# A change to a kernel

A Trainium2 kernel in raw Bass. Each change is traced through the code before it is run; then its result is given, and at the end why.

## The inputs

From the reference program:

~~~python
kernel_name = 'mk_gps_d2_gnn_r8_1495c2'
~~~

The reference program's inputs, by name, type and shape:

~~~text
x: float32 [6250, 256]
src: int32 [200000]
dst: int32 [200000]
edge_type_8: int32 [200000]
node_type_4: int32 [6250]
L0_gnn_k_linears: float32 [4, 256, 256]
L0_gnn_q_linears: float32 [4, 256, 256]
L0_gnn_v_linears: float32 [4, 256, 256]
L0_gnn_a_linears: float32 [4, 256, 256]
L0_gnn_relation_att: float32 [8, 4, 64, 64]
L0_gnn_relation_msg: float32 [8, 4, 64, 64]
L0_gnn_relation_pri: float32 [8, 4]
L0_gnn_skip: float32 [4]
L0_mix_Wqkv: float32 [1536, 256]
L0_mix_Wout: float32 [256, 512]
L0_mix_bout: float32 [256]
L0_ffn_attention_mask: float32 [8, 1, 1, 512]
L0_ffn_wr: float32 [256, 1]
L0_ffn_br: float32 [1]
L0_ffn_w1: float32 [256, 1024]
L0_ffn_b1: float32 [1024]
L0_ffn_w2: float32 [1024, 256]
L0_ffn_b2: float32 [256]
L1_gnn_W1: float32 [256, 64]
L1_gnn_b1: float32 [64]
L1_gnn_g1: float32 [64]
L1_gnn_be1: float32 [64]
L1_gnn_W2: float32 [64, 2]
L1_gnn_b2: float32 [2]
L1_gnn_g2: float32 [2]
L1_gnn_be2: float32 [2]
L1_gnn_Wd: float32 [2, 256]
L1_gnn_bd: float32 [256]
L1_mix_w_norm1: float32 [256]
L1_mix_w_qkv: float32 [256, 768]
L1_mix_w_out: float32 [256, 256]
L1_mix_b_out: float32 [256]
L1_mix_w_norm2: float32 [256]
L1_ffn_Wr: float32 [256, 8]
L1_ffn_br: float32 [8]
L1_ffn_W1: float32 [8, 256, 256]
L1_ffn_b1: float32 [8, 256]
L1_ffn_g1: float32 [8, 256]
L1_ffn_be1: float32 [8, 256]
L1_ffn_m1: float32 [8, 256]
L1_ffn_v1: float32 [8, 256]
L1_ffn_W2: float32 [8, 256, 256]
L1_ffn_b2: float32 [8, 256]
L1_ffn_g2: float32 [8, 256]
L1_ffn_be2: float32 [8, 256]
L1_ffn_m2: float32 [8, 256]
L1_ffn_v2: float32 [8, 256]
L1_ffn_Wo: float32 [8, 256, 256]
L1_ffn_bo: float32 [8, 256]
~~~

## The kernel

This version passes the check below. Parts that the changes do not touch are left out, as marked.

~~~python
from contextlib import ExitStack
import numpy as np
import concourse.bass as bass
# ... lines 4 to 9 stand in the diff
AX = mybir.AxisListType
P = 128
N = 6250
D = 256
E = 200000
NT = 50
NP = NT * P
NB = 50
BW = 126
RB = 13
T = RB * P
G = 8
GROUPS = 208
FULL = E // P
REST = E - FULL * P
NEG = -1.0e30
R, H, DK = 8, 4, 64
C_CNT, C_LAST, C_M, C_EX, C_V = 0, 1, 2, 6, 10
CW = C_V + D
NS = 52
# ... lines 30 to 36 left out
        self.eng, self.sem, self.n, self.base = eng, sem, 0, 0
    def done(self, ins):
        ins.then_inc(self.sem, 1)
        self.n += 1
        return ins
    def settle(self):
        self.eng.wait_ge(self.sem, self.base + self.n)
    def link(self, ins):
        self.done(ins)
        self.settle()
    def enter(self, i, per):
        self.outer, self.per = self.n, per
# ... lines 49 to 54 left out
def wait_after(eng, sems, i, s, back=0, per=1, less=0):
    j = s - back
    count = (i + j // len(sems) + 1) * per - less
    if not (isinstance(count, int) and count <= 0):
        eng.wait_ge(sems[j % len(sems)], count)
def wait_count(eng, sem, count):
    if not (isinstance(count, int) and count <= 0):
        eng.wait_ge(sem, count)
def in_turns(eng, groups, slots, parts, peeled=1):
# ... lines 64 to 77 left out
def index_tables(nc, sem, bank, c, dram, src, dst, etype, ntype):
    with ExitStack() as ctx:
        def sbt(name, shape, dt=F32):
            return ctx.enter_context(nc.sbuf_tensor(name, shape, dt))
        raw = sbt("raw_edges", [P, 4, RB, P], I32)
# ... lines 83 to 93 left out
        first = sbt("first_step", [P, NB])
        shift = sbt("tile_less_step", [P, NB])
        delta = sbt("delta", [P, 2, NB - 1])
        chosen = sbt("chosen", [P, RB, NB - 1])
# ... lines 98 to 100 left out
        slot_i = sbt("carry_slot_i", [P, 1], I32)
        tile_f = sbt("tile_f", [P, RB])
        tile_i = sbt("tile_i", [P, RB], I32)
        blk = sbt("blk", [P, RB])
        blk_i = sbt("blk_i", [P, RB], I32)
        st = sbt("step_rows", [P, RB, 5, P])
        rel = sbt("rel", [P, RB, P])
        inb = sbt("inb", [P, RB, P])
        rels = sbt("rels", [P, RB, P])
        mask = sbt("mask_s", [P, RB, P + 1])
        key = sbt("key", [P, RB])
# ... lines 112 to 117 stand in the diff
        tiles_i, tiles, first_tile = sbt("tiles_i", [P, 4], I32), sbt("tiles", [P, 4]), sbt("first_tile", [P, 4])
        base, fifty = sbt("base", [P, 4]), sbt("fifty", [P, 1])
        node, at = sbt("node_no", [P, NT]), sbt("at", [P, NT])
        at_i, at_of = sbt("at_i", [P, 3, NT], I32), sbt("at_of", [P, 2, NT])
        kind_f, kind_i = sbt("kind_f", [1, NS]), sbt("kind_i", [1, NS], I32)
        valid, order_f, order_i = sbt("valid", [P, NS]), sbt("order_f", [P, 2, NS]), sbt("order_i", [P, 2, NS], I32)
        place_hot = st[:].rearrange("p b c j -> p (b c j)")[:, 0:NT * P].rearrange("p (t n) -> p t n", n=P)
        tile_hot = cols[:].rearrange("p k c g -> p (k c g)")[:, 0:NT * NS].rearrange("p (t n) -> p t n", n=NS)
        types_cleared, types_in, tri_made, types_counted, types_spread, placed, sorted_, order_ready = (
            sem(x) for x in ("types_cleared", "types_in", "tri_made", "types_counted", "types_spread", "nodes_placed",
                             "nodes_sorted", "order_ready"))
        loaded, filled, dve, tabled, counted, spread = (sem(x) for x in (
# ... lines 130 to 136 stand in the diff
        def _(sp):
            sp.wait_ge(types_cleared, 1)
            sp.dma_start(types_i[0:N // NT, :], ntype.rearrange("(p t) -> p t", t=NT)).then_inc(types_in, 16)
            sp.wait_ge(filled, 3)
            for n, (a, off) in enumerate(((dst, 0), (dst, 1), (src, 0), (etype, 0))):
                sp.dma_start(raw[:, n, 0:12, :], a[off:off + 12 * P * P].rearrange("(b p j) -> p b j", p=P, j=P)).then_inc(loaded, 16)
                rows = FULL - 12 * P
                sp.dma_start(raw[0:rows, n, 12, :],
                             a[off + 12 * P * P:off + FULL * P].rearrange("(p j) -> p j", j=P)).then_inc(loaded, 16)
                sp.dma_start(raw[rows:rows + 1, n, 12, 0:REST - off],
                             a[FULL * P + off:E].rearrange("(a j) -> a j", a=1)).then_inc(loaded, 16)
            last = dst[0:FULL * P].rearrange("(t j) -> t j", j=P)[:, P - 1:P]
            sp.dma_start(prev_i[1:P, 0:1], last[0:P - 1, :], allow_slow_non_contiguous=True).then_inc(loaded, 16)
            for b in range(1, RB):
                rows = min(P, FULL - (b * P - 1))
                sp.dma_start(prev_i[0:rows, b:b + 1], last[b * P - 1:b * P - 1 + rows, :],
                             allow_slow_non_contiguous=True).then_inc(loaded, 16)
            sp.wait_ge(written, 1)
            sp.dma_start(dram["tile_rows"].rearrange("(b p) n -> p b n", p=P),
                         tab[:].rearrange("p b c j -> p b (c j)")).then_inc(tabled, 16)
# ... lines 157 to 165 left out
            sp.dma_start(dram["keys"].rearrange("(b p) -> p b", p=P), key[:], allow_slow_non_contiguous=True).then_inc(stored, 16)
            sp.dma_start(dram["blocks"].rearrange("(b p) -> p b", p=P), blk_i[:], allow_slow_non_contiguous=True).then_inc(stored, 16)
            sp.wait_ge(copied, RB)
            sp.dma_start(dram["cols"].rearrange("p k c g -> p (k c g)"),
# ... lines 170 to 176 stand in the diff
            v.memset(types_i[:], 9).then_inc(types_cleared, 1)
            v.memset(raw[:, 0:2, :, :], N).then_inc(filled, 1)
            v.memset(raw[:, 2:4, :, :], 0).then_inc(filled, 1)
            v.memset(prev_i[:], -1).then_inc(filled, 1)
            v.wait_ge(types_in, 16)
            v.wait_ge(c["ready"], c["n"])
            ch.done(v.tensor_scalar(fifty[:], c["pcol"][:], float(NT), 1.0, ALU.mult, ALU.add))
            ch.link(v.tensor_copy(types[:], types_i[:]))
            ch.done(v.tensor_scalar(node[:], c["iota"][:, 0:NT], fifty[:], None, ALU.add))
# ... lines 186 to 190 left out
                ch.done(v.tensor_tensor_scan(rank[:, n, :], is_type[:, n, :], c["zero"][:, 0:NT], 0.0, ALU.add, ALU.add))
# ... lines 192 to 197 left out
            ch.link(v.tensor_tensor_scan(first_tile[:], tiles[:], c["zero"][:, 0:4], 0.0, ALU.add, ALU.add))
            ch.link(v.tensor_tensor(first_tile[:], first_tile[:], tiles[:], ALU.subtract))
            ch.done(v.tensor_scalar(kind_f[:], c["iota"][0:1, 0:NS], first_tile[0:1, 1:2], None, ALU.is_ge))
            ch.link(v.scalar_tensor_tensor(base[:], first_tile[:], float(P), bank[4][:, 0:4], ALU.mult, ALU.add))
            ch.done(v.scalar_tensor_tensor(kind_f[:], c["iota"][0:1, 0:NS], first_tile[0:1, 2:3], kind_f[:], ALU.is_ge, ALU.add))
            ch.link(v.tensor_tensor(rank[:], rank[:], base[:].unsqueeze(2).broadcast_to([P, 4, NT]), ALU.add))
            ch.done(v.scalar_tensor_tensor(kind_f[:], c["iota"][0:1, 0:NS], first_tile[0:1, 3:4], kind_f[:], ALU.is_ge, ALU.add))
# ... lines 205 to 212 left out
            ch.done(v.tensor_tensor(tile_hot, c["iota"][:, 0:NS].unsqueeze(1).broadcast_to([P, NT, NS]),
                                    at_of[:, 1, :].unsqueeze(2).broadcast_to([P, NT, NS]), ALU.is_equal))
            ch.done(v.tensor_tensor(place_hot, c["iota"][:].unsqueeze(1).broadcast_to([P, NT, P]),
                                    at_of[:, 0, :].unsqueeze(2).broadcast_to([P, NT, P]), ALU.is_equal))
            ch.settle()
            v.tensor_tensor(tile_hot, tile_hot, node[:].unsqueeze(2).broadcast_to([P, NT, NS]), ALU.mult).then_inc(placed, 1)
# ... lines 219 to 230 left out
            ch.done(v.tensor_scalar(edge_of[:], c["iota"][:, 0:NB - 1].unsqueeze(1).broadcast_to([P, RB, NB - 1]),
                                    float(BW), float(BW), ALU.mult, ALU.add))
# ... lines 233 to 248 left out
            ch.link(v.tensor_tensor_scan(first[:], wide[:], c["zero"][:, 0:NB], 0.0, ALU.add, ALU.add))
# ... lines 250 to 272 left out
            v.tensor_copy(tile_i[:], tile_f[:]).then_inc(ready, 1)
            ch.done(v.tensor_copy(slot_i[:], c["pcol"][:]))
# ... lines 275 to 298 left out
            ch.link(v.scalar_tensor_tensor(key[:], st[:, :, 0, 0], 1.0, cin[:], ALU.add, ALU.mult))
            v.tensor_scalar(key[:], key[:], -1.0, None, ALU.add).then_inc(inblock, 1)
            for b in range(RB):
                v.wait_ge(turned, b + 1)
                k0, k1 = b * P // G, (b + 1) * P // G
                for x in range(5):
                    o = (ends if x % 2 else cols)[:, k0:k1, x // 2, :]
                    if x < 2:
                        o = o.bitcast(I32)
                    ch.done(v.tensor_copy(o, bank[2 * (b % 2) + x // 4][:, (x % 4) * P:(x % 4 + 1) * P]
# ... lines 309 to 314 stand in the diff
            g.affine_select(out=tri[:], in_=c["ones"][:], compare_op=ALU.is_gt, fill=0.0, base=0, pattern=[[1, P]],
                            channel_multiplier=-1).then_inc(tri_made, 1)
            g.wait_ge(ready, 1)
            g.wait_ge(sorted_, 1)
            g.wait_ge(tabled, 16)
            for b in range(RB):
                g.indirect_dma_start(out=st[:, b, :, :].rearrange("p c j -> p (c j)"), out_offset=None,
                                     in_=dram["tile_rows"],
                                     in_offset=bass.IndirectOffsetOnAxis(ap=tile_i[:, b:b + 1].bitcast(U32), axis=0)
                                     ).then_inc(gathered, 16)
        @block.tensor
        def _(t):
            t.wait_ge(c["ready"], c["n"])
# ... lines 328 to 330 left out
            t.matmul(bank[4][:, 4:8], c["ones"][:], of_type[:], start=True, stop=True).then_inc(types_spread, 1)
            t.wait_ge(placed, 1)
# ... lines 333 to 336 left out
            t.matmul(bank[0][:, 0:NB], c["ones"][:], later[:], start=True, stop=True).then_inc(spread, 1)
            t.wait_ge(gathered, 16 * RB)
            t.wait_ge(inblock, 1)
            for b in range(RB):
# ... lines 341 to 344 left out
                ins.then_inc(turned, 1)
def constants(nc, sb, sem):
    ident = sb("ident", [P, P])
    iota_i = sb("iota_i", [P, P], I32)
    iota = sb("iota", [P, P])
    pcol_i = sb("pcol_i", [P, 1], I32)
    pcol = sb("pcol", [P, 1])
    tile_no_i = sb("tile_no_i", [P, RB], I32)
    tile_no = sb("tile_no", [P, RB])
    ones = sb("ones", [P, P])
    zero = sb("zero", [P, 512])
    made, ready = sem("iotas_made"), sem("constants_ready")
    with nc.Block() as block:
        @block.gpsimd
        def _(g):
            g.memset(ident[:], 0.0).then_inc(made, 1)
            g.iota(iota_i[:], pattern=[[1, P]], base=0, channel_multiplier=0).then_inc(made, 1)
            g.iota(pcol_i[:], pattern=[[0, 1]], base=0, channel_multiplier=1).then_inc(made, 1)
            g.iota(tile_no_i[:], pattern=[[P, RB]], base=0, channel_multiplier=1).then_inc(made, 1)
            g.wait_ge(made, 4)
            g.affine_select(out=ident[:], in_=ident[:], compare_op=ALU.not_equal, fill=1.0, base=0,
                            pattern=[[-1, P]], channel_multiplier=1).then_inc(ready, 1)
        @block.vector
        def _(v):
            v.wait_ge(made, 4)
            v.tensor_copy(iota[:], iota_i[:]).then_inc(ready, 1)
            v.tensor_copy(pcol[:], pcol_i[:]).then_inc(ready, 1)
            v.tensor_copy(tile_no[:], tile_no_i[:]).then_inc(ready, 1)
            v.memset(ones[:], 1.0).then_inc(ready, 1)
            v.memset(zero[:], 0.0).then_inc(ready, 1)
    return dict(ident=ident, iota=iota, pcol=pcol, tile_no=tile_no, ones=ones, zero=zero, ready=ready, n=6)
LT = 5
def layernorm_turned(nc, sem, name, bank, c, x_dram, xt, xn_dram=None):
    with ExitStack() as ctx:
        def sbt(nm, shape, dt=F32):
            return ctx.enter_context(nc.sbuf_tensor(f"{name}_{nm}", shape, dt))
        def pair(nm):
            return [sem(f"{name}_{nm}{s}") for s in range(2)]
        groups = NT // LT
# ... lines 384 to 390 left out
        x_in, stats_made, var_ready, sd_ready, rs_ready, xn_ready, turned, taken, stored = (
# ... lines 392 to 394 left out
        block = ctx.enter_context(nc.Block())
        rows = x_dram.rearrange("(g t p) d -> g p t d", p=P, t=LT)
        @block.sync
        def _(sp):
            with sp.Fori(0, groups // 2) as i:
                for s in range(2):
                    sp.wait_ge(xn_ready[s], i * LT)
                    sp.dma_start(x[:, s], rows[bass.ds(i * 2 + s, 1)].rearrange("g p t d -> (g p) t d")
                                 ).then_inc(x_in[s], 16)
# ... lines 404 to 447 left out
        def _(a):
            a.wait_ge(eps_ready, 1)
            with a.Fori(0, groups // 2) as i:
                for s in range(2):
                    a.wait_ge(var_ready[s], i * LT + LT)
                    a.wait_ge(rs_ready[s], i)
                    a.activation(sd[:, s, :], mv[:, s, :, 1], ACT.Sqrt, bias=eps[:]).then_inc(sd_ready[s], 1)
# ... lines 455 to 470 left out
        def sbt(nm, shape, dt=F32):
            return ctx.enter_context(nc.sbuf_tensor(f"nt_{nm}", shape, dt))
        def sems(*names):
            return (sem(f"nt_{n}") for n in names)
# ... lines 475 to 499 left out
        order_in, w_in, wm_in, zeroed, w_turned, w_made, wm_turned, wo_turned, wm_ready = sems(
            "order_in", "w_in", "wm_in", "zeroed", "w_turned", "w_made", "wm_turned", "wo_turned", "wm_ready")
        eps_ready, stats_made, var_ready, sd_ready, inverted, rs_ready, xn_ready, x_turned, xt_taken = sems(
            "eps_ready", "stats_made", "var_ready", "sd_ready", "inverted", "rs_ready", "xn_ready", "x_turned", "xt_taken")
        picked, q_made, q_taken, kv_made, kv_taken, table_made, low_taken, high_taken = sems(
            "picked", "q_made", "q_taken", "kv_made", "kv_taken", "table_made", "low_taken", "high_taken")
        projected, halves_taken, squared, ss_ready, sdm_ready, paired, roots, normed, summed = sems(
            "projected", "halves_taken", "squared", "ss_ready", "sdm_ready", "paired", "roots", "normed", "summed")
# ... lines 508 to 512 left out
        q_stored, stored = ([sem(f"nt_{n}{s}") for s in range(2)] for n in ("q_stored", "stored"))
        LOADS = 6 + 1 + 8
        block = ctx.enter_context(nc.Block())
# ... lines 516 to 691 left out
            v.tensor_copy(rsm[:, 0, 0:2], c["ones"][:, 0:2]).then_inc(dots_ready, 1)
            v.wait_ge(m2_made, 1)
            ch.link(v.tensor_copy(m2[:], psum[:, 0:4, 0:D]))
            v.tensor_copy(rsm[:, 1, 0:2], c["ones"][:, 0:2]).then_inc(m2_ready, 1)
# ... lines 696 to 826 left out
SLOTS = 4
# ... lines 828 to 840 left out
    CHUNK = 16
    with ExitStack() as ctx:
        def sbt(nm, shape, dt=F32):
            return ctx.enter_context(nc.sbuf_tensor(f"ae_{nm}", shape, dt))
        def slots(nm):
            return [sem(f"ae_{nm}{s}") for s in range(SLOTS)]
# ... lines 847 to 860 left out
        blocks = step_sums[0:1].rearrange("p m n -> p (m n)")[:, 0:T // 2].bitcast(I32)
        packed_f = step_sums[0:1].rearrange("p m n -> p (m n)")[:, T // 2:T // 2 + T // G]
        packed = sbt("packed", [1, T // G], I32)
        less_p = sbt("less_partition", [P, 1])
        q_in, blocks_in, cleared, place_ready = (sem(f"ae_{n}") for n in ("q_in", "blocks_in", "cleared", "place_ready"))
        pack_chain, packed_ready = sem("ae_pack_chain"), sem("ae_packed_ready")
        rows_in, loaded, gathered, node_hot, expanded, scored, turned = (
            slots(n) for n in ("rows_in", "loaded", "gathered", "node_hot", "expanded", "scored", "turned"))
        maxed, back, exps, weighted, edge_hot, marked = (
            slots(n) for n in ("maxed", "back", "exps", "weighted", "edge_hot", "marked"))
# ... lines 871 to 876 left out
        block = ctx.enter_context(nc.Block())
# ... lines 878 to 888 left out
            def rows(i):
                for s in range(SLOTS):
                    k = i * SLOTS + s
                    wait_count(sp, expanded[s], i)
                    sp.dma_start(oht[:, s, :], dram["rel_rows"][bass.ds(k * G, G)].rearrange("g n -> (g n)")
                                 .unsqueeze(0).broadcast_to([P, G * P])).then_inc(rows_in[s], 16)
                    wait_count(sp, weighted[s], i * 2)
                    sp.dma_start(mk[:, s, :], dram["mask"][bass.ds(k * G, G)].rearrange("g h n -> (g h) n")
                                 ).then_inc(loaded[s], 16)
# ... lines 898 to 988 left out
            v.tensor_scalar(less_p[:], c["pcol"][:], -1.0, None, ALU.mult).then_inc(place_ready, 1)
# ... lines 990 to 1063 left out
            def look_up(i, s):
                at[:] = [t.snap(x) for x in blocks_of(t, packed, i * SLOTS + s)]
# ... lines 1066 to 1105 left out
        def sbt(nm, shape, dt=F32):
            return ctx.enter_context(nc.sbuf_tensor(f"mc_{nm}", shape, dt))
        row = sbt("row", [P, CW])
# ... lines 1109 to 1115 left out
        dab, ab, add = sbt("dab", [P, 2, H]), sbt("ab", [P, 2, H]), sbt("add", [P, CW])
        zrow = sbt("zrow", [NP - NB * BW, CW])
        (rows_in, keys_in, zeroed, zstored, dve, indexed, node_in, merged, scattered, tri_made) = (
            sem(f"mc_{n}") for n in ("rows_in", "keys_in", "zeroed", "zstored", "dve", "indexed", "node_in", "merged",
                                     "scattered", "tri_made"))
        m_ready, m_turned, mt_ready, m_spread, dw_ready, w_ready, scaled, added, dab_ready, ab_ready = (
            sem(f"mc_{n}") for n in ("m_ready", "m_turned", "mt_ready", "m_spread", "dw_ready", "w_ready", "scaled",
                                     "added", "dab_ready", "ab_ready"))
        gate = sem("mc_gate")
        block = ctx.enter_context(nc.Block())
# ... lines 1126 to 1211 left out
        def _(a):
            with a.Fori(0, RB) as b:
                a.wait_ge(dw_ready, b + 1)
                a.activation(w[:], dw[:], ACT.Exp).then_inc(w_ready, 1)
                a.wait_ge(dab_ready, b * 2 + 2)
                a.activation(ab[:], dab[:], ACT.Exp).then_inc(ab_ready, 1)
# ... lines 1218 to 1231 left out
        def sbt(nm, shape, dt=F32):
            return ctx.enter_context(nc.sbuf_tensor(f"aa_{nm}", shape, dt))
        def sems(*names):
            return (sem(f"aa_{n}") for n in names)
        S = 8
# ... lines 1237 to 1241 left out
        rows = sbt("rows", [P, S, CW])
# ... lines 1243 to 1249 left out
        order_in, w_in, sg_ready, wa_ready, agg_ready, turned, aggt_ready, made, out_ready, zeroed = sems(
            "order_in", "w_in", "sg_ready", "wa_ready", "agg_ready", "turned", "aggt_ready", "made", "out_ready", "zeroed")
        bounded, inverted, biased, cnt_in, sd_ready, dinv_ready = sems(
            "bounded", "inverted", "biased", "cnt_in", "sd_ready", "dinv_ready")
        rows_in, xr_in, xs_in, stored = ([sem(f"aa_{n}{s}") for s in range(S)] for n in ("rows_in", "xr_in", "xs_in", "stored"))
        block = ctx.enter_context(nc.Block())
# ... lines 1256 to 1295 left out
        def _(a):
            a.wait_ge(w_in, 64)
            a.activation(sg[:], skip[:], ACT.Sigmoid).then_inc(sg_ready, 1)
            for j in range(NS):
                a.wait_ge(turned, j + 1)
                wait_count(a, made, j - S + 1)
                a.activation(aggt[:, j % S].rearrange("p c n -> p (c n)"), bank[j % 4][:, 0:D], ACT.Copy).then_inc(aggt_ready, 1)
            a.wait_ge(cnt_in, 16)
            a.activation(dinv[:], cnt[:], ACT.Sqrt, bias=c["ones"][:, 0:1]).then_inc(sd_ready, 1)
# ... lines 1305 to 1375 left out
    PER = 6
    with ExitStack() as ctx:
        def sbt(nm, shape, dt=F32):
            return ctx.enter_context(nc.sbuf_tensor(f"rf_{nm}", shape, dt))
        def sems(*names):
            return (sem(f"rf_{n}") for n in names)
# ... lines 1382 to 1550 left out
            def evict(k):
                v.wait_ge(y_made, k + 1)
                v.tensor_tensor(y[:, k, :], bank[4 + k % 2][:, 0:D], b2[:], ALU.add).then_inc(y_taken, 1)
# ... lines 1554 to 1584 left out
HID = 64
# ... lines 1586 to 1596 left out
        def sbt(nm, shape, dt=F32):
            return ctx.enter_context(nc.sbuf_tensor(f"lp_{nm}", shape, dt))
# ... lines 1599 to 1620 left out
        def _(sp):
            sp.dma_start(wf[:], w1.rearrange("(c p) n -> p c n", p=P)).then_inc(w_in, 16)
            def load(i, s):
                wait_after(sp, xn_ready, i, s, 2, per=LT)
                sp.dma_start(x[:, s], rows[i * 2 + s]).then_inc(x_in[s], 16)
            spelled_out(groups, 2, ((0, load),))
# ... lines 1627 to 1729 left out
        def sbt(nm, shape, dt=F32):
            return ctx.enter_context(nc.sbuf_tensor(f"g1_{nm}", shape, dt))
        def sems(*names):
            return (sem(f"g1_{n}") for n in names)
        def slots(nm):
            return [sem(f"g1_{nm}{s}") for s in range(S)]
# ... lines 1736 to 2035 left out
        def sbt(nm, shape, dt=F32):
            return ctx.enter_context(nc.sbuf_tensor(f"{name}_{nm}", shape, dt))
        def sems(*names):
            return (sem(f"{name}_{n}") for n in names)
# ... lines 2040 to 2050 left out
        def _(sp):
            if not on_chip:
                sp.dma_start(h[:], sums_in.rearrange("(t p) n -> p t n", p=P)).then_inc(w_in, 16)
                sp.dma_start(o[:], own.rearrange("(t p) n -> p t n", p=P)).then_inc(w_in, 16)
            for n, x in enumerate(w):
                sp.dma_start(vec[:, n, :], x.unsqueeze(0).broadcast_to([P, W])).then_inc(w_in, 16)
            if w_next is not None:
                sp.dma_start(wnx[:].rearrange("p a b -> p (a b)"),
                             w_next.rearrange("a b -> (a b)").unsqueeze(0).broadcast_to([P, W * 2])).then_inc(w_in, 16)
        @block.gpsimd
        def _(g):
            g.iota(node[:], pattern=[[P, NT]], base=0, channel_multiplier=1).then_inc(iota_made, 1)
        @block.tensor
        def _(t):
            for n in range(2):
                t.wait_ge(part_ready, n + 1)
                t.matmul(bank[0][:, 0:W], c["ones"][:], part[:], start=True, stop=True).then_inc(mean_made, 1)
        @block.scalar
        def _(a):
            a.wait_ge(var_ready, 1)
            a.activation(sd[:], part[:], ACT.Sqrt, bias=eps[:]).then_inc(sd_ready, 1)
# ... lines 2072 to 2110 left out
def layernorm_with_graph(nc, sem, name, bank, c, r_dram, zn, w_graph, xt, x_out):
    with ExitStack() as ctx:
        def sbt(nm, shape, dt=F32):
            return ctx.enter_context(nc.sbuf_tensor(f"{name}_{nm}", shape, dt))
# ... lines 2115 to 2133 left out
        def _(sp):
            for n in range(2):
                sp.dma_start(vec[:, n, :], w_graph[n].unsqueeze(0).broadcast_to([P, D])).then_inc(w_in, 16)
            def load(i, s):
                k = i * 2 + s
                wait_after(sp, xn_ready, i, s, 3, per=LT)
                wait_count(sp, stored[k % 3], k // 3 * 16)
                sp.dma_start(x[:, k % 3], rows[k]).then_inc(x_in[k % 3], 16)
            spelled_out(groups, 2, ((0, load),))
        @block.gpsimd
        def _(g):
            def store(i, s):
                k = i * 2 + s
                g.wait_ge(added[k % 3], (k // 3 + 1) * 2 * LT)
                g.dma_start(out[k], x[:, k % 3]).then_inc(stored[k % 3], 16)
            spelled_out(groups, 2, ((0, store),))
            for s in range(3):
                g.wait_ge(stored[s], (groups - s + 2) // 3 * 16)
        @block.vector
        def _(v):
# ... lines 2154 to 2172 left out
            def normalise(i, s):
# ... lines 2174 to 2177 left out
                wait_after(v, turned, i, s, 2)
                for n in range(LT):
                    v.tensor_scalar(xn[:, s, n, :], x[:, k % 3, n, :], mv[:, s, n, 0:1], rs[:, s, n:n + 1],
                                    ALU.subtract, ALU.mult).then_inc(xn_ready[s], 1)
# ... lines 2182 to 2185 left out
        def _(a):
            a.wait_ge(eps_ready, 1)
            def root(i, s):
                wait_after(a, var_ready, i, s, per=LT)
                wait_after(a, rs_ready, i, s, 2)
                a.activation(sd[:, s, :], mv[:, s, :, 1], ACT.Sqrt, bias=eps[:]).then_inc(sd_ready[s], 1)
            def take(i, s):
                wait_after(a, turned, i, s)
                first = (i * 2 + s) * LT * P
                for cc in range(2):
                    for n in range(3):
                        w = min(2, LT - 2 * n)
                        a.activation(xt[:, cc, first + 2 * n * P:first + (2 * n + w) * P].rearrange("p (t n) -> p t n", n=P),
                                     bank[3 * s + n][:, 0:w * D].rearrange("p (t c n) -> p t c n", c=2, n=P)[:, :, cc, :],
                                     ACT.Copy).then_inc(taken[s], 1)
            spelled_out(groups, 2, ((0, root), (-2, take)))
        @block.tensor
        def _(t):
            def turn(i, s):
                wait_after(t, taken, i, s, 2, per=6)
                for n in range(LT):
                    wait_after(t, xn_ready, i, s, per=LT, less=LT - 1 - n)
                    for cc in range(2):
                        ins = t.transpose(bank[3 * s + n // 2][:, (n % 2) * D + cc * P:(n % 2) * D + (cc + 1) * P],
                                          xn[:, s, n, cc * P:(cc + 1) * P], c["ident"][:])
                ins.then_inc(turned[s], 1)
# ... lines 2212 to 2349 stand in the diff
    with ExitStack() as ctx:
        def sbt(nm, shape, dt=F32):
            return ctx.enter_context(nc.sbuf_tensor(f"em_{nm}", shape, dt))
        def sems(*names):
            return (sem(f"em_{n}") for n in names)
# ... lines 2355 to 2365 left out
        w_in, bn_in, dve, eps_ready, root_ready, fac_ready, fac_turned, affine_ready = sems(
            "w_in", "bn_in", "dve", "eps_ready", "root_ready", "fac_ready", "fac_turned", "affine_ready")
        logits_made, logits_biased, logits_turned, logits_taken, centred, exped, x_in_sem, started = sems(
            "logits_made", "logits_biased", "logits_turned", "logits_taken", "centred", "exped", "x_in", "started")
        h1_made, h1_taken, h2_made, h2_taken, y_made, y_added, stored = sems(
# ... lines 2371 to 2373 left out
        rows = x_in.rearrange("(t p) d -> p t d", p=P)
        ROW_LAST = N - (NT - 2) * P
        @block.sync
        def _(sp):
# ... lines 2378 to 2381 left out
            sp.dma_start(br[:], w["br"].unsqueeze(1), allow_slow_non_contiguous=True).then_inc(w_in, 16)
# ... lines 2383 to 2387 left out
            with sp.Fori(0, NI) as i:
                sp.wait_ge(started, i * 2)
                sp.dma_start(x[:], rows[:, bass.ds(i * 2, 2), :]).then_inc(x_in_sem, 16)
        @block.gpsimd
        def _(g):
            with g.Fori(0, NI - 1) as i:
                g.wait_ge(y_added, i * 2 * NE + 2 * NE)
                g.dma_start(out[bass.ds(i * 2 * P, 2 * P), :].rearrange("(t p) d -> p t d", p=P), o[:]).then_inc(stored, 16)
            g.wait_ge(y_added, NI * 2 * NE)
            g.dma_start(out[(NT - 2) * P:N, :], o[0:ROW_LAST, 0, :]).then_inc(stored, 16)
            g.wait_ge(stored, 16 * NI)
# ... lines 2399 to 2448 left out
        def _(a):
# ... lines 2450 to 2460 left out
            with a.Fori(0, NI) as i:
                for e in range(NE + 1):
                    for layer, f, made, taken, read, b, h in ((0, e, h1_made, h1_taken, h2_made, 0, h1),
# ... lines 2464 to 2468 left out
                        for cc in range(2):
                            k = 2 * f + cc
                            ins = a.activation(h[:, f % 2, cc, :], bank[b + f % 2][:, cc * 2 * P:(cc + 1) * 2 * P], ACT.Relu,
                                               bias=affine[:, layer, 1, k:k + 1], scale=affine[:, layer, 0, k:k + 1])
# ... lines 2473 to 2522 left out
def stage(build, nc, *args):
    taken = []
    def sem(name):
        taken.append(nc.alloc_semaphore(name=name))
        return taken[-1]
# ... lines 2528 to 2531 left out
def graph_network(nc, args, out):
    def scratch(name, shape, dt=F32):
        return nc.dram_tensor(name, shape, dt).ap()
# ... lines 2535 to 2538 left out
    dram = dict(
        tile_rows=scratch("tile_rows", (T, 5 * P)), rel_rows=scratch("rel_rows", (T, P)),
        mask=scratch("run_ends", (T, H, P + 1)), keys=scratch("carry_keys", (T,)), blocks=scratch("step_blocks", (T,), I32),
        cols=scratch("edge_columns", (P, T // G, 3, G)), ends=scratch("edge_ends", (P, T // G, 2, G)), table=scratch("edge_table", (R * N, 2 * D)),
# ... lines 2543 to 2549 stand in the diff
    with ExitStack() as ctx:
        def sb(name, shape, dt=F32):
            return ctx.enter_context(nc.sbuf_tensor(name, shape, dt))
        psum = ctx.enter_context(nc.psum_tensor("psum", [P, 8, 512], F32))
# ... lines 2554 to 2557 left out
        zt, zs, zn = (sb(n, [P, NT, 2]) for n in ("zt", "zs", "zn"))
# ... lines 2559 to 2595 left out
~~~

## The check

Each version is built for the chip and then run in the instruction-level simulator with its race detector on. The run must end, and the outputs must be finite and agree with the reference within bounds. A version can fail by a data race, a semaphore race, a deadlock, NaN or inf, wrong values, a read of memory that it has not written, or a refusal by the build. The simulator fills memory that was never written with NaN and refuses most reads of bytes that still belong to an earlier tile. The race detector takes semaphore waits and drains, with what follows from them, as order. Queue order serves between TensorE's matmuls and transposes, except in the row-tile case below; on another engine it does not order a compute instruction's write after an earlier compute instruction's read, whatever the distance. It also counts as data races, when nothing orders them, two engines on one PSUM bank and 32-partition quadrant, reads included; two matmuls from different row tiles of one tiling mode into one bank and quadrant; and two Pool instructions in which different Q7 cores both read or both write the same 16 partitions, the cores being counted from each operand's start partition. A wait on an engine's compute instruction covers its earlier compute instructions. Most reads of SBUF or PSUM bytes last written under another tensor's name are refused, padding included.

## Change 1, to the kernel above

~~~diff
--- before.py
+++ after.py
@@ -4,6 +4,7 @@
 from concourse import mybir
 F32 = mybir.dt.float32
 I32 = mybir.dt.int32
+BF16 = mybir.dt.bfloat16
 U32 = mybir.dt.uint32
 ALU = mybir.AluOpType
 ACT = mybir.ActivationFunctionType
@@ -112,6 +113,7 @@
         cin = sbt("cin", [P, RB])
         cols = sbt("cols_s", [P, T // G, 3, G], F32)
         ends = sbt("ends_s", [P, T // G, 2, G], F32)
+        low = sbt("low", [P, RB, P], BF16)
         types_i, types = sbt("types_i", [P, NT], I32), sbt("types_f", [P, NT])
         is_type, rank = sbt("is_type", [P, 4, NT]), sbt("rank", [P, 4, NT])
         of_type, tri = sbt("of_type", [P, 4]), sbt("earlier", [P, P])
@@ -130,7 +132,7 @@
             "edges_loaded", "edges_filled", "index_chain", "tile_rows_written", "tiles_counted", "tile_counts_spread"))
         ready, gathered, turned, copied, stored = (sem(x) for x in (
             "step_tiles_ready", "step_rows_gathered", "columns_turned", "columns_copied", "tables_stored"))
-        written = sem("tile_rows_ready")
+        written, low_ready = sem("tile_rows_ready"), sem("low_ready")
         inblock = sem("block_columns_ready")
         block = ctx.enter_context(nc.Block())
         @block.sync
@@ -170,7 +172,9 @@
                          cols[:].rearrange("p k c g -> p (k c g)")).then_inc(stored, 16)
             sp.dma_start(dram["ends"].rearrange("p k c g -> p (k c g)"),
                          ends[:].rearrange("p k c g -> p (k c g)")).then_inc(stored, 16)
-            sp.wait_ge(stored, 16 * (8 + RB))
+            sp.wait_ge(low_ready, 1)
+            sp.dma_start(dram["low"].rearrange("(b p) j -> p b j", p=P), low[:]).then_inc(stored, 16)
+            sp.wait_ge(stored, 16 * (9 + RB))
         @block.vector
         def _(v):
             ch = Chain(v, dve)
@@ -309,6 +313,9 @@
                                           .rearrange("p (k g) -> p k g", g=G)))
                 ch.settle()
                 v.tensor_copy(tile_f[:, 0:1], slot[:]).then_inc(copied, 1)
+            ch.link(v.tensor_copy(raw[:, 0], st[:, :, 1, :]))
+            ch.link(v.tensor_scalar(raw[:, 1], raw[:, 0], P - 1, None, ALU.bitwise_and))
+            v.tensor_copy(low[:], raw[:, 1]).then_inc(low_ready, 1)
         @block.gpsimd
         def _(g):
             g.wait_ge(c["ready"], c["n"])
@@ -2212,138 +2219,199 @@
             spelled_out(groups, 2, ((0, turn),))
 def gcn_edges_narrow(nc, sem, psum, bank, c, dram, zt, sums):
     W = 2
-    S = 2
-    groups = -(-(FULL + 1) // (G * S)) * S
+    S = 4
+    ROWS = 8
+    PER = 4
+    COLS = W * NT
+    CHUNK = PER * PER
+    CT = 32
     with ExitStack() as ctx:
         def sbt(nm, shape, dt=F32):
             return ctx.enter_context(nc.sbuf_tensor(f"gn_{nm}", shape, dt))
-        def slots(nm):
-            return [sem(f"gn_{nm}{s}") for s in range(S)]
-        ends = sbt("ends", [P, RB, 2, P])
-        ends_i = sbt("ends_i", [P, RB, 2, P], I32)
-        part_i = sbt("part_i", [P, RB, 2, P], I32)
-        tiles, places = sbt("tiles", [P, RB, 2, P]), sbt("places", [P, RB, 2, P])
-        cols = sbt("cols", [P, 3, T])
-        row = sbt("row", [P, S, G * P])
-        tile_hot = sbt("tile_hot", [P, S, 2, G, NT])
+        def sems(*names):
+            return (sem(f"gn_{n}") for n in names)
+        ends = sbt("ends", [P, GROUPS, 2, G])
+        tile_i, tile = sbt("tile_i", [P, GROUPS, G], I32), sbt("tile", [P, GROUPS, G])
+        zc, rest = sbt("zc", [P, W, NT]), sbt("rest", [P, 2, W, NT])
+        z3 = sbt("z3", [P, 3, W, NT], BF16)
+        row = sbt("row", [P, ROWS, G * P], BF16)
+        hot = sbt("hot", [P, S, G * P], BF16)
+        picked = sbt("picked", [P, S, G, W, NT])
+        pair = sbt("pair", [P, S, G, CT])
         place = sbt("place", [P, S, G, P])
-        picked = sbt("picked", [P, G, NT, W])
-        pair = sbt("pair", [P, G, W])
-        spread = sbt("spread", [P, S, G, NT, W])
-        less_p = sbt("less_partition", [P, 1])
-        ends_in, chain, split, turned, kept, low_stored, less_ready, ready, summed = (
-            sem(f"gn_{n}") for n in ("ends_in", "chain", "split", "turned", "kept", "low_stored", "less_ready", "ready",
-                                     "summed"))
-        row_in, row_hot, tiles_far, tiles_hot, place_hot, looked_up, chosen, paired, spread_made, added = (
-            slots(n) for n in ("row_in", "row_hot", "tiles_far", "tiles_hot", "place_hot", "looked_up", "chosen", "paired",
-                               "spread_made", "added"))
+        out = sbt("out", [P, 2, PER * P])
+        turned = sbt("turned", [P, RB, P])
+        blk_i, blk = sbt("blk_i", [P, RB], I32), sbt("blk", [P, RB])
+        odd_i, odd = sbt("odd_i", [P, 1], I32), sbt("odd", [P, 1])
+        block_hot, of_channel = sbt("block_hot", [P, RB, NB]), sbt("of_channel", [P, RB, W, NB])
+        res, tiles = sbt("res", [W * NB, P]), sbt("tiles", [NT, W, P])
+        ends_in, blocks_in, chain, cleared, tiles_ready, z_ready, channels_ready = sems(
+            "ends_in", "blocks_in", "chain", "cleared", "tiles_ready", "z_ready", "channels_ready")
+        row_hot, looked_up, picks_made, paired, far, placed, scattered, evicted = sems(
+            "row_hot", "looked_up", "picks_made", "paired", "far", "placed", "scattered", "evicted")
+        joined, res_ready, zeroed, res_stored, tiles_in, tiles_turned = sems(
+            "joined", "res_ready", "zeroed", "res_stored", "tiles_in", "tiles_turned")
+        row_in = [sem(f"gn_row_in{s}") for s in range(ROWS)]
+        kept = [sem(f"gn_kept{s}") for s in range(2)]
+        back = sem("gn_back")
         block = ctx.enter_context(nc.Block())
+        EVICTIONS = GROUPS // PER
         @block.sync
         def _(sp):
-            sp.dma_start(ends[:].rearrange("p b c j -> p b (c j)"),
-                         dram["tile_rows"].rearrange("(b p) n -> p b n", p=P)[:, :, 0:2 * P]).then_inc(ends_in, 16)
-            sp.wait_ge(split, 1)
-            sp.dma_start(dram["low"].rearrange("(b p) j -> p b j", p=P), places[:, :, 1, :]).then_inc(low_stored, 16)
-            sp.wait_ge(low_stored, 16)
-            with sp.Fori(0, groups // S) as i:
-                for s in range(S):
-                    sp.wait_ge(looked_up[s], i)
-                    sp.dma_start(row[:, s, :], dram["low"][bass.ds((i * S + s) * G, G)].rearrange("g n -> (g n)")
-                                 .unsqueeze(0).broadcast_to([P, G * P])).then_inc(row_in[s], 16)
+            def rows(k):
+                wait_count(sp, row_hot, k - ROWS + 1)
+                sp.dma_start(row[:, k % ROWS, :], dram["low"][k * G:(k + 1) * G, :].rearrange("g n -> (g n)").unsqueeze(0)
+                             .broadcast_to([P, G * P])).then_inc(row_in[k % ROWS], 16)
+            def keep(m):
+                sp.wait_ge(evicted, m + 1)
+                for n in range(PER):
+                    sp.dma_start(dram["pair_sums"].rearrange("(m k q c) n -> m q c k n", k=PER, q=PER, c=W)[m, n],
+                                 out[CT * n:CT * n + W, m % 2].rearrange("c (k n) -> c k n", k=PER)).then_inc(kept[m % 2], 16)
+            def bring_back(x):
+                for n in range(2):
+                    sp.wait_ge(kept[n], (x + 1) * PER // 2 * PER * 16)
+                sp.dma_start(turned[:, x, :], dram["pair_sums"][x * P:(x + 1) * P, :]).then_inc(back, 16)
+            sp.dma_start(ends[:].rearrange("p k c g -> p (k c g)"), dram["ends"].rearrange("p k c g -> p (k c g)")).then_inc(ends_in, 16)
+            for k in range(ROWS):
+                rows(k)
+            sp.dma_start(blk_i[:], dram["blocks"].rearrange("(x p) -> p x", p=P), allow_slow_non_contiguous=True
+                         ).then_inc(blocks_in, 16)
+            sp.dma_start(dram["narrow"][:, NB * BW:NP], c["zero"][0:W, 0:NP - NB * BW]).then_inc(zeroed, 16)
+            for k in range(GROUPS):
+                if k + ROWS < GROUPS:
+                    rows(k + ROWS)
+                if k % PER == PER - 1 and k >= 2 * PER:
+                    keep(k // PER - 2)
+                if k % CHUNK == CHUNK - 1 and k >= 2 * CHUNK:
+                    bring_back(k // CHUNK - 2)
+            keep(EVICTIONS - 2)
+            keep(EVICTIONS - 1)
+            bring_back(RB - 2)
+            bring_back(RB - 1)
+            sp.wait_ge(res_ready, 1)
+            for n in range(W):
+                sp.dma_start(dram["narrow"][n, 0:NB * BW].rearrange("(b p) -> b p", p=BW), res[n * NB:(n + 1) * NB, 0:BW]
+                             ).then_inc(res_stored, 16)
+            sp.wait_ge(zeroed, 16)
+            sp.wait_ge(res_stored, 32)
+            sp.dma_start(tiles[:], dram["narrow"].rearrange("c (t p) -> t c p", p=P)).then_inc(tiles_in, 16)
         @block.scalar
         def _(a):
-            a.wait_ge(less_ready, 1)
-            def hot(i, s):
-                wait_after(a, row_in, i, s, per=16)
-                a.activation(row[:, s, :], row[:, s, :], ACT.Square, bias=less_p[:]).then_inc(row_hot[s], 1)
-                wait_after(a, row_hot, i, s, per=2, less=1)
-                a.activation(row[:, s, :], row[:, s, :], ACT.Relu, bias=c["ones"][:, 0:1], scale=-1.0
-                             ).then_inc(row_hot[s], 1)
-                both = tile_hot[:, s].rearrange("p x n t -> p (x n t)")
-                wait_after(a, tiles_far, i, s, per=2)
-                a.activation(both, both, ACT.Square).then_inc(tiles_hot[s], 1)
-                wait_after(a, tiles_hot, i, s, per=2, less=1)
-                a.activation(both, both, ACT.Relu, bias=c["ones"][:, 0:1], scale=-1.0).then_inc(tiles_hot[s], 1)
-            in_turns(a, groups, S, ((0, hot),))
-        @block.gpsimd
-        def _(g):
-            g.wait_ge(ready, 1)
-            def distance(i, s):
-                wait_after(g, spread_made, i, s, S)
-                first = (i * S + s) * G
-                for x in range(2):
-                    g.tensor_tensor(tile_hot[:, s, x], c["iota"][:, 0:NT].unsqueeze(1).broadcast_to([P, G, NT]),
-                                    cols[:, x, bass.ds(first, G)].unsqueeze(2).broadcast_to([P, G, NT]), ALU.subtract
-                                    ).then_inc(tiles_far[s], 1)
-            in_turns(g, groups, S, ((0, distance),))
-        @block.tensor
-        def _(t):
-            t.wait_ge(split, 1)
-            for b in range(RB):
-                if b >= 2:
-                    t.wait_ge(kept, b - 1)
-                for x, a in enumerate((tiles[:, b, 0, :], tiles[:, b, 1, :], places[:, b, 0, :])):
-                    ins = t.transpose(bank[b % 2][:, x * P:(x + 1) * P], a, c["ident"][:])
-                ins.then_inc(turned, 1)
-            t.wait_ge(kept, RB)
-            t.matmul(bank[6], c["zero"][:, 0:P], c["zero"][:], start=True, stop=False, skip_group_check=True)
-            def look_up(i, s):
-                wait_after(t, row_hot, i, s, per=2)
-                wait_after(t, chosen, i, s, S, per=2)
+            def distances(k):
+                wait_count(a, scattered, k - S + 1)
                 for n in range(G):
-                    ins = t.matmul(bank[2 * s + n // 4][:, (n % 4) * NT * W:(n % 4 + 1) * NT * W], row[:, s, n * P:(n + 1) * P],
-                                   zt[:].rearrange("p t c -> p (t c)"), start=True, stop=True)
-                ins.then_inc(looked_up[s], 1)
-            def scatter(i, s):
-                wait_after(t, spread_made, i, s)
-                wait_after(t, place_hot, i, s)
-                for n in range(G):
-                    ins = t.matmul(bank[6][:, 0:NT * W], place[:, s, n, :], spread[:, s, n].rearrange("p t c -> p (t c)"),
-                                   start=False, stop=False, skip_group_check=True)
-                ins.then_inc(added[s], 1)
-            in_turns(t, groups, S, ((1, look_up), (0, scatter)))
-            for s in range(S):
-                t.wait_ge(added[s], groups // S)
-            t.sem_inc(summed, 1)
+                    a.activation(place[:, k % S, n, :], c["iota"][:], ACT.Square, bias=ends[:, k, 1, n:n + 1], scale=-1.0
+                                 ).then_inc(far, 1)
+            def places(k):
+                a.wait_ge(far, (k + 1) * G)
+                a.activation(place[:, k % S], place[:, k % S], ACT.Relu, bias=c["ones"][:, 0:1], scale=-1.0).then_inc(placed, 1)
+            def evict(m):
+                a.wait_ge(scattered, (m + 1) * PER)
+                if m >= 2:
+                    a.wait_ge(kept[m % 2], m // 2 * PER * 16)
+                a.activation(out[:, m % 2, :], bank[4 + m % 2], ACT.Copy).then_inc(evicted, 1)
+            a.wait_ge(ends_in, 16)
+            distances(0)
+            distances(1)
+            places(0)
+            for k in range(GROUPS):
+                if k + 2 < GROUPS:
+                    distances(k + 2)
+                if k + 1 < GROUPS:
+                    places(k + 1)
+                if k % PER == 1 and k > PER:
+                    evict(k // PER - 1)
+            evict(EVICTIONS - 1)
         @block.vector
         def _(v):
             ch = Chain(v, chain)
-            v.tensor_scalar(less_p[:], c["pcol"][:], -1.0, None, ALU.mult).then_inc(less_ready, 1)
+            def row_hots(k):
+                v.wait_ge(row_in[k % ROWS], (k // ROWS + 1) * 16)
+                wait_count(v, looked_up, k - S + 1)
+                v.tensor_scalar(hot[:, k % S, :], row[:, k % ROWS, :], c["pcol"][:], None, ALU.is_equal).then_inc(row_hot, 1)
+            def pick(k):
+                v.wait_ge(looked_up, k + 1)
+                for n in range(G):
+                    v.scalar_tensor_tensor(picked[:, k % S, n], c["iota"][:, 0:NT].unsqueeze(1).broadcast_to([P, W, NT]),
+                                           tile[:, k, n:n + 1], bank[k % 2 * 2 + n // 4][:, n % 4 * COLS:(n % 4 + 1) * COLS]
+                                           .rearrange("p (c t) -> p c t", c=W), ALU.is_equal, ALU.mult).then_inc(picks_made, 1)
+            def total(k):
+                v.wait_ge(picks_made, (k + 1) * G)
+                wait_count(v, scattered, k - S + 1)
+                v.tensor_reduce(pair[:, k % S, :, 0:W], picked[:, k % S], AX.X, ALU.add).then_inc(paired, 1)
+            v.memset(pair[:], 0.0).then_inc(cleared, 1)
+            ch.done(v.tensor_copy(odd_i[:], c["pcol"][:]))
+            ch.link(v.tensor_copy(zc[:], zt[:].rearrange("p t c -> p c t")))
+            ch.done(v.tensor_scalar(odd_i[:], odd_i[:], 1, None, ALU.bitwise_and))
+            ch.link(v.tensor_copy(z3[:, 0], zc[:]))
+            ch.done(v.tensor_copy(odd[:], odd_i[:]))
+            ch.link(v.tensor_tensor(rest[:, 0], zc[:], z3[:, 0], ALU.subtract))
+            ch.link(v.tensor_copy(z3[:, 1], rest[:, 0]))
+            ch.link(v.tensor_tensor(rest[:, 1], rest[:, 0], z3[:, 1], ALU.subtract))
+            v.tensor_copy(z3[:, 2], rest[:, 1]).then_inc(z_ready, 1)
+            row_hots(0)
+            row_hots(1)
             v.wait_ge(ends_in, 16)
-            ch.link(v.tensor_copy(ends_i[:], ends[:]))
-            ch.link(v.tensor_scalar(part_i[:], ends_i[:], 7, None, ALU.logical_shift_right))
-            ch.link(v.tensor_copy(tiles[:], part_i[:]))
-            ch.link(v.scalar_tensor_tensor(places[:], tiles[:], float(-P), ends[:], ALU.mult, ALU.add))
-            v.tensor_copy(ends[:, 0, 0, 0:1], tiles[:, 0, 0, 0:1]).then_inc(split, 1)
-            for b in range(RB):
-                v.wait_ge(turned, b + 1)
-                v.tensor_copy(cols[:, :, b * P:(b + 1) * P], bank[b % 2][:, 0:3 * P].rearrange("p (c n) -> p c n", c=3)
-                              ).then_inc(kept, 1)
-            v.wait_ge(kept, RB)
-            v.tensor_copy(ends[:, 0, 0, 0:1], tiles[:, 0, 0, 0:1]).then_inc(ready, 1)
-            def choose(i, s):
-                first = (i * S + s) * G
-                wait_after(v, looked_up, i, s)
-                wait_after(v, tiles_hot, i, s, per=2)
-                wait_after(v, paired, i, s, 1)
+            ch.link(v.tensor_scalar(tile_i[:], ends[:, :, 0, :].bitcast(I32), 7, None, ALU.logical_shift_right))
+            v.tensor_copy(tile[:], tile_i[:]).then_inc(tiles_ready, 1)
+            v.wait_ge(tiles_ready, 1)
+            v.wait_ge(cleared, 1)
+            for k in range(GROUPS):
+                pick(k)
+                if k + 2 < GROUPS:
+                    row_hots(k + 2)
+                total(k)
+                if k == 8:
+                    v.wait_ge(blocks_in, 16)
+                    ch.link(v.tensor_copy(blk[:], blk_i[:]))
+                    ch.link(v.tensor_tensor(block_hot[:], c["iota"][:, 0:NB].unsqueeze(1).broadcast_to([P, RB, NB]),
+                                            blk[:].unsqueeze(2).broadcast_to([P, RB, NB]), ALU.is_equal))
+                    ch.link(v.tensor_scalar(of_channel[:, :, 1, :], block_hot[:], odd[:], None, ALU.mult))
+                    v.tensor_tensor(of_channel[:, :, 0, :], block_hot[:], of_channel[:, :, 1, :], ALU.subtract
+                                    ).then_inc(channels_ready, 1)
+            v.wait_ge(joined, 1)
+            v.tensor_copy(res[:], bank[6][0:W * NB, 0:P]).then_inc(res_ready, 1)
+            v.wait_ge(tiles_turned, 1)
+            v.tensor_copy(sums[:].rearrange("p t c -> p c t"), bank[7][:, 0:W * 64].rearrange("p (c t) -> p c t", c=W)[:, :, 0:NT])
+        @block.tensor
+        def _(t):
+            def look_up(k):
+                t.wait_ge(row_hot, k + 1)
+                wait_count(t, picks_made, (k - 1) * G)
+                for n in range(G):
+                    for x in range(3):
+                        ins = t.matmul(bank[k % 2 * 2 + n // 4][:, n % 4 * COLS:(n % 4 + 1) * COLS], hot[:, k % S, n * P:(n + 1) * P],
+                                       z3[:, x].rearrange("p c t -> p (c t)"), start=x == 0, stop=x == 2)
+                ins.then_inc(looked_up, 1)
+            def scatter(k):
+                m = k // PER
+                t.wait_ge(paired, k + 1)
+                t.wait_ge(placed, k + 1)
+                wait_count(t, evicted, m - 1)
                 for h in range(2):
-                    v.tensor_tensor(picked[:, 4 * h:4 * h + 4], bank[2 * s + h][:, 0:4 * NT * W]
-                                    .rearrange("p (n t c) -> p n t c", t=NT, c=W),
-                                    tile_hot[:, s, 1, 4 * h:4 * h + 4].unsqueeze(3).broadcast_to([P, 4, NT, W]), ALU.mult
-                                    ).then_inc(chosen[s], 1)
-                wait_after(v, added, i, s, S)
-                v.tensor_tensor(place[:, s], c["iota"][:].unsqueeze(1).broadcast_to([P, G, P]),
-                                cols[:, 2, bass.ds(first, G)].unsqueeze(2).broadcast_to([P, G, P]), ALU.is_equal
-                                ).then_inc(place_hot[s], 1)
-                wait_after(v, chosen, i, s, per=2)
-                wait_after(v, spread_made, i, s, 1)
-                v.tensor_reduce(pair[:], picked[:].rearrange("p n t c -> p n c t"), AX.X, ALU.add).then_inc(paired[s], 1)
-                wait_after(v, paired, i, s)
-                v.tensor_tensor(spread[:, s], tile_hot[:, s, 0].unsqueeze(3).broadcast_to([P, G, NT, W]),
-                                pair[:].unsqueeze(2).broadcast_to([P, G, NT, W]), ALU.mult).then_inc(spread_made[s], 1)
-            in_turns(v, groups, S, ((0, choose),))
-            v.wait_ge(summed, 1)
-            v.tensor_copy(sums[:].rearrange("p t c -> p (t c)"), bank[6][:, 0:NT * W])
+                    for q in range(PER):
+                        n = 2 * q + h
+                        ins = t.matmul(bank[4 + m % 2][CT * q:CT * (q + 1), k % PER * P:(k % PER + 1) * P], pair[:, k % S, n, :],
+                                       place[:, k % S, n, :], start=h == 0, stop=h == 1)
+                ins.then_inc(scattered, 1)
+            t.wait_ge(z_ready, 1)
+            look_up(0)
+            for k in range(GROUPS):
+                if k + 1 < GROUPS:
+                    look_up(k + 1)
+                if k:
+                    scatter(k - 1)
+            scatter(GROUPS - 1)
+            t.wait_ge(channels_ready, 1)
+            t.wait_ge(back, RB * 16)
+            for x in range(RB):
+                ins = t.matmul(bank[6][0:W * NB, 0:P], of_channel[:, x].rearrange("p c b -> p (c b)"), turned[:, x, :],
+                               start=x == 0, stop=x == RB - 1)
+            ins.then_inc(joined, 1)
+            t.wait_ge(tiles_in, 16)
+            for n in range(W):
+                ins = t.transpose(bank[7][:, n * 64:n * 64 + NT], tiles[:, n, :], c["ident"][0:NT, 0:NT])
+            ins.then_inc(tiles_turned, 1)
 NE = 8
 EPS_EXP = 1e-3
 def expert_mixture(nc, sem, psum, bank, c, xt, w, x_in, out):
@@ -2543,7 +2611,8 @@
         q=scratch("queries", (NP, D)), sums=scratch("node_sums", (NP, CW)), carry=scratch("carried", (T, CW)),
         order=scratch("node_order", (P, 2, NS), I32), valid=scratch("valid_nodes", (P, NS)),
         kinds=scratch("tile_types", (NS,), I32), x_sorted=scratch("x_sorted", (NS * P, D)),
-        xt_kept=scratch("xt_kept", (P, 2, NS * P)), low=scratch("source_places", (T, P)))
+        xt_kept=scratch("xt_kept", (P, 2, NS * P)), low=scratch("source_places", (T, P), BF16), pair_sums=scratch("pair_sums", (T, P)),
+        narrow=scratch("narrow_sums", (2, NP)))
     x1, x2, x3 = (scratch(f"x{n + 1}", (NP, D)) for n in range(3))
     xn1, xn2 = scratch("xn1", (NP, D)), scratch("xn2", (NP, D))
     r3, y1, s1 = scratch("r3", (NP, D)), scratch("y1", (NP, HID)), scratch("s1", (NP, HID))
~~~

### Trace

1. Hunks in order.
   - A `BF16` name is added.
   - `index_tables` gains `low` [P,13,128] bf16, semaphore `low_ready`, one more store on `stored` (8+RB becomes 9+RB), and three Vector ops over `raw[:,0]`, `raw[:,1]` and `low`.
   - `gcn_edges_narrow` is rewritten. It uses banks 0-3 for look-ups, 4/5 for scatter, 6 for the join and 7 for the final turn. It has `row` ×8, `hot`/`picked`/`pair`/`place` ×4, `out` ×2, and new semaphores.
   - Scratch `low` becomes bf16; `pair_sums` (1664,128) and `narrow` (2,6400) are new.

2. `index_tables` tail. Does `raw[:, 0]` overwrite something still being read? The loads into `raw` are over before the tile rows are made. The Vector reads of `raw` lie before many `ch.settle()` waits, the last one in the `turned` loop. Each new op is linked: copy, wait, and, wait, then `low` with `low_ready`. The operands are fp32→int32, int32 & 127, int32→bf16, and 0..127 is exact in bf16. `st` is read by TensorE but only read here, and its gather was needed for `inblock`. One new DMA matches one new 16 in the wait. No cycle: Vector never waits on `stored` in a printed line.

3. Space. `low` adds 13·128·2 = 3328 bytes in `index_tables`, whose total cannot be formed from printed lines. The narrow stage holds ends 13312, tile_i and tile 13312, row 16384, hot 8192, picked 12800, pair 4096, place 16384, out 4096, turned 6656, the block tables 7800 and about 3.5 KB more: near 106 KB. The old one held about 119 KB, so that stage shrinks.

4. Row loads. `rows(k)` waits `row_hot >= k-7`. Row slot k%8 was read by `row_hots(k-8)`, which makes the count k-7, exactly right. `row_hots(k)` waits `row_in[k%8] >= (k//8+1)*16`; the next DMA on that semaphore follows that read, so no two loads mix there. For k=207: slot 7, value 26·16 = 416.

5. `hot` slot k%4: written after `looked_up >= k-3`, and `look_up(k-4)` gives k-3. Legal operands: bf16 row, fp32 `[P,1]` scalar, bf16 result. The matmul is bf16 by bf16 into fp32, three parts of z with `start=x == 0`. Three bf16 parts carry fp32's 24 bits, and each product is with 0 or 1, so values survive. Each n closes its group before the next start clears bits in the bank, and cleared bits leave earlier data alone. Columns reach 400 of 512.

6. Banks 0-3. `look_up(k)` waits `picks_made >= (k-1)*8`, that is `pick(k-2)` done, the last reader of the same pair of banks. k=2 waits 8; k=207 waits 1648. `pick(k)` waits `looked_up >= k+1`. No Vector read meets a TensorE write there.

7. `picked` slot k%4 has no direct wait against `total(k-4)`, and queue order is not enough for write after read on Vector. `pick(k)` waits on `look_up(k)`, which waited `row_hot >= k+1`. `row_hots(k)` is issued in trip k-2, after `total(k-3)`. A wait on it covers the earlier Vector instructions, `total(k-4)` included. For k=4: `row_hots(4)` is in trip 2, after `total(1)` and `total(0)`. Ordered through TensorE.

8. `pair` and `place`. `total(k)` waits picks 8(k+1) and `scattered >= k-3`. Columns 2..31 are zero from the memset, whose `cleared` is waited for. `distances(k)` waits the same count, and `places(k)` waits `far >= 8(k+1)` before its in-place Relu. Scatter waits `paired` and `placed` at k+1. All four slots are protected.

9. Scatter, banks 4/5. Stationary [128,32], moving [128,128], output partitions 32q..32q+31. Four groups are open in one bank, but in four different quadrants. The Trainium skill's PSUM page makes zero regions bank × quadrant and calls such groups independent. All use the full 128 rows, so there are no different row tiles. Each group is h=0 start, h=1 stop. The next k starts new columns; the old ones are finished. Eviction reads 128 partitions × 512 columns, all written since the stationary has 32 columns. Scatter waits `evicted >= m-1`, hence evict(m-2).

10. Evict and keep. Scalar trips k=5,9,...,205 evict m=0..50, and the tail evicts 51. `evict(2)` waits `kept[0] >= 64`, all four DMAs of `keep(0)`. Sync keeps m=0 at k=11 through m=49 at k=207, then 50 and 51. `keep(m+2)` follows `evict(m+2)`, which waited for `keep(m)`, so increments of different rounds do not mix. `bring_back(0)` at k=47 waits 128 on each parity, meaning m=0..3. The loop ends with x=10 and the tail does 11 and 12. `back >= 208` is the full total.

11. Can it stall? `total(k)` needs `scatter(k-4)`; TensorE runs `scatter(k-3)` before `look_up(k)`, needing of Vector only `total(k-3)`. `scatter(8)` needs `evict(0)`, issued by Scalar at k=5 after distances(7), needing only scattered 4. `evict(2)` needs `keep(0)`, behind rows(19), needing row_hot 12 from Vector trip 9. Vector at k=8 waits `blocks_in`, issued after the eight unwaited rows. Each arrow points backwards, so no cycle appears.

12. Indices. Row r of `pair_sums` = 32m+8k+2q+c = 2·(pair of steps)+c; 52·32 = 1664. `blk[r]` is the block of step r, and parity of p picks c since x·128 is even. This needs both steps of a pair in one block. The attention stage's `blocks` view of T//2 entries points to pairs sharing a block; the lines building it are left out. Likewise `ends[:, :, 0]` must be the source and `ends[:, :, 1]` the place in the block, set in omitted lines. The printed bitcast of x=1 to I32 agrees with the integer shift.

13. Tail. of_channel gives output partitions c·50+b, 100 of them. `res[n*50:(n+1)*50, 0:126]` fills 6300 nodes and zeros fill 100; both are waited for before `tiles`. The transpose is [50,128] with a 50×50 identity into columns n·64..n·64+49, and the Vector copy takes only those. Every DRAM byte read is written first. `out` DMAs take two partitions per quadrant into [c,k,n], matching shapes.

14. Weighing. No printed line gives a race, a cycle or an illegal operand. What remains rests on the unseen layout of paired steps, of `st` column 1 and of `ends`, where a mismatch would give wrong values. The riskiest new access is the write to `picked` slot k%4 after `total(k-4)`, closed by `t.wait_ge(row_hot, k + 1)` together with `v.wait_ge(looked_up, k + 1)`. The forecast is a pass.

Verdict before the run: it passes the check (chance of passing: 77 in 100).

### Result

The version passed the check. It also gave the right result on a Trainium2 chip.

## Why change 1 passed

A near version failed with a semaphore race:

~~~text
SemaphoreRace: SP (I-27452) increments semaphore 133:gn_back0 from 96 to 112 and is not ordered after PE (I-40758)'s wait for it >= 96, which can be met by SP (I-27436) (incremented it to 96) and also by this update: on hardware the wait may pass after either.
~~~

From that version to this one:

~~~diff
--- before.py
+++ after.py
@@ -2254,5 +2254,5 @@
         row_in = [sem(f"gn_row_in{s}") for s in range(ROWS)]
         kept = [sem(f"gn_kept{s}") for s in range(2)]
-        back = [sem(f"gn_back{s}") for s in range(2)]
+        back = sem("gn_back")
         block = ctx.enter_context(nc.Block())
         EVICTIONS = GROUPS // PER
@@ -2271,5 +2271,5 @@
                 for n in range(2):
                     sp.wait_ge(kept[n], (x + 1) * PER // 2 * PER * 16)
-                sp.dma_start(turned[:, x, :], dram["pair_sums"][x * P:(x + 1) * P, :]).then_inc(back[x % 2], 16)
+                sp.dma_start(turned[:, x, :], dram["pair_sums"][x * P:(x + 1) * P, :]).then_inc(back, 16)
             sp.dma_start(ends[:].rearrange("p k c g -> p (k c g)"), dram["ends"].rearrange("p k c g -> p (k c g)")).then_inc(ends_in, 16)
             for k in range(ROWS):
@@ -2404,6 +2404,6 @@
             scatter(GROUPS - 1)
             t.wait_ge(channels_ready, 1)
+            t.wait_ge(back, RB * 16)
             for x in range(RB):
-                t.wait_ge(back[x % 2], (x // 2 + 1) * 16)
                 ins = t.matmul(bank[6][0:W * NB, 0:P], of_channel[:, x].rearrange("p c b -> p (c b)"), turned[:, x, :],
                                start=x == 0, stop=x == RB - 1)
~~~

The easiest place to break was the read-back of the pair sums. Sync issues 13 DMAs, `bring_back(0)` to `bring_back(12)`, and never waits for one to land before issuing the next.

`t.wait_ge(back, RB * 16)` keeps this right. It asks for 13·16 = 208, the sum of all increments, so no subset can meet it and no later increment exists.

The near version alternated two semaphores and waited `(x // 2 + 1) * 16` before each matmul. Even x gives `gn_back0` seven increments, up to 112. The wait for 96 belongs to x=10. The increment from 96 to 112 is that of x=12, issued in Sync's tail with nothing ordering it after TensorE's wait or after the increments that the wait counted. Two semaphores separate only neighbours, x=10 from x=11, not x=10 from x=12.

The message reports the race. The Trainium skill's DMA page gives the hardware ground: a DMA's 16 comes from engines finishing separately, so two DMAs in flight on one semaphore can meet a wait before the earlier has landed. The matmul could then read stale `turned[:, 10, :]`; that effect was not run.

The trace in hindsight. The forecast was right. Step 10 decided it: `bring_back` runs x=0..10 in the loop and 11, 12 in the tail, and 208 is the full total. It closed the risk without saying why a smaller count would race. Step 14 ranked the `picked` reuse as riskiest; its ordering holds (`row_hots(4)` follows `total(1)`), but no run shown tests its removal. The `kept` waits recount correctly: 128 per parity at x=0, 1664 at x=12.

Step 12 rested on left-out lines and a guess for the pairs sharing a block and the meaning of `ends`; step 3 left the `index_tables` total open. The right values and the accepted build settle these doubts for this kernel.

To carry over. Where a change issues several DMAs without waiting between them and a consumer waits on their shared semaphore, check whether a later DMA's increment is ordered neither after the wait for an earlier one nor after the increments which that wait counts. Alternating two semaphores does not help once three can be in flight; waiting for the full total does.
